# A change to a kernel

A Trainium2 kernel in Tile. Each change is traced through the code before it is run; then its result is given, and at the end why.

## The inputs

From the reference program:

~~~python
kernel_name = 'mk_gnn_resnorm_d1_gnn_r8_658456'
_drawn_inputs = setup_inputs
def setup_inputs(seed: int=0):
    np.random.seed(seed)
    _w = jnp.asarray
    def _rec_inputs():
        import jax
        import jax.numpy as jnp
        _gk = jax.random.key(seed)
        x = -0.0005121 + 1.001 * jax.random.normal(jax.random.fold_in(_gk, 1), (12500, 64), jnp.float32)
        src = jax.random.randint(jax.random.fold_in(_gk, 2), (400000,), 0, 12500, jnp.int32)
        dst = jnp.minimum((12500 * jax.random.uniform(jax.random.fold_in(_gk, 3), (400000,)) ** 2.0).astype(jnp.int32), 99999)
        _o = jnp.argsort(dst, stable=True)
        src = src[_o]
        dst = dst[_o]
        edge_attr_64 = -9.77346e-05 + 0.999888 * jax.random.normal(jax.random.fold_in(_gk, 12), (400000, 64), jnp.float32)
        return (x, src, dst, edge_attr_64)
    x, src, dst, edge_attr_64 = _rec_inputs()
    def _L0_gnn_setup():
        import jax, jax.numpy as jnp
        import numpy as np
        N_NODES = 6250
        N_EDGES = 100000
        NDIM_IN = 64
        EDIM = 64
        NDIM_OUT = 64
        key = jax.random.key(seed)
        ks = jax.random.split(key, 8)
        def xav(k, shape):
            fan_in, fan_out = (shape[0], shape[-1])
            std = np.sqrt(2.0) * np.sqrt(2.0 / (fan_in + fan_out))
            return jax.random.normal(k, shape, dtype=jnp.float32) * std
        return {'nfeats': jax.random.normal(ks[0], (N_NODES, NDIM_IN), dtype=jnp.float32), 'efeats': jax.random.normal(ks[1], (N_EDGES, EDIM), dtype=jnp.float32), 'W_ne': xav(ks[2], (NDIM_IN + EDIM, NDIM_OUT)), 'W_attn': xav(ks[3], (2 * NDIM_IN + EDIM, 1)), 'b_attn': jnp.zeros((1,), dtype=jnp.float32), 'W_out': xav(ks[4], (NDIM_IN + NDIM_OUT, NDIM_OUT)), 'src': jax.random.randint(ks[5], (N_EDGES,), 0, N_NODES, dtype=jnp.int64 if jax.config.jax_enable_x64 else jnp.int32), 'dst': jax.random.randint(ks[6], (N_EDGES,), 0, N_NODES, dtype=jnp.int64 if jax.config.jax_enable_x64 else jnp.int32)}
    _L0_gnn_all = _L0_gnn_setup()
    _L0_gnn_in = {k: v for k, v in _L0_gnn_all.items() if k in ('W_ne', 'W_attn', 'b_attn', 'W_out')}
    del _L0_gnn_all
    return {'x': x, 'src': src, 'dst': dst, 'edge_attr_64': edge_attr_64, 'L0_gnn_W_ne': _L0_gnn_in['W_ne'], 'L0_gnn_W_attn': _L0_gnn_in['W_attn'], 'L0_gnn_b_attn': _L0_gnn_in['b_attn'], 'L0_gnn_W_out': _L0_gnn_in['W_out']}
def setup_inputs(seed=0):
    import zlib
    import numpy as np
    out = dict(_drawn_inputs(seed))
    spreads = {}
    factors = {}
    for name, (base, spread) in spreads.items():
        noise = np.random.default_rng([zlib.crc32(name.encode()), seed]).standard_normal(out[name].shape)
        drawn = base * np.exp(spread * noise) if base else spread * noise
        out[name] = jnp.asarray(drawn.astype(out[name].dtype))
    for name, factor in factors.items():
        out[name] = (out[name] * factor).astype(out[name].dtype)
    return out
~~~

## The kernel

This version passes the check below. Parts that the changes do not touch are left out, as marked.

~~~python
from contextlib import ExitStack, nullcontext
import concourse.bass as bass
import concourse.tile as tile
from concourse import mybir
from concourse.bass import ds
from concourse.masks import make_identity
from concourse._compat import with_exitstack
F32 = mybir.dt.float32
I32 = mybir.dt.int32
AF = mybir.ActivationFunctionType
OP = mybir.AluOpType
AX = mybir.AxisListType
P = 128
# ... lines 14 to 23 left out
BIG = 6
# ... lines 25 to 41 left out
DBL = 4
HB = 4
RING = 2048
NBC = 4
LATE = 8.0
NOW = 2
STEPS = {"ends": 8, "tile0": (11, 14, 19, 24), "look0": 16, "look1": 21, "count2": 28, "count3": 33,
         "now": (37, 40, 43, 46), "edges": 48, "look": 51, "count": 54}
# ... lines 50 to 56 left out
def sorted_path(ctx, tc, x, dst, idx, edge, w_ne, w_attn, b_attn, w_out, out, flag):
    nc = tc.nc
    N, D = x.shape
    E = edge.shape[0]
    NB = (N + P - 1) // P
    NFULL = N // P
    TAIL = N - NFULL * P
# ... lines 64 to 67 left out
    within = "a destination is a node"
# ... lines 69 to 90 left out
    widths = [width(b0 + G) for b0, G in zip(starts, sizes)]
# ... lines 92 to 157 left out
    nc.vector.tensor_reduce(own, ident.rearrange("p (h n) -> p h n", n=ND), axis=AX.X, op=OP.add)
    node = const.tile([P, ND], F32, name="node")
    nc.vector.tensor_reduce(node, ident.rearrange("p (h n) -> p n h", n=ND), axis=AX.X, op=OP.add)
# ... lines 161 to 164 left out
    feats = loop.enter_context(tc.tile_pool(name="feats", bufs=ZB))
    tiny = loop.enter_context(tc.tile_pool(name="tiny", bufs=2))
    psum = loop.enter_context(tc.tile_pool(name="psum", bufs=2, space=bass.MemoryType.PSUM))
    def cut(bank, *widths):
        at, out_ = 0, []
# ... lines 170 to 175 left out
    slots, count_, alpha, win, ysum = cut(fixed, S, P, T * BG, SG * S, SG * T)
# ... lines 177 to 185 left out
    w_edge = w_edge.unsqueeze(1)
# ... lines 187 to 199 left out
        at = 0
# ... lines 201 to 205 left out
    def dense_places(srcs, fit):
# ... lines 207 to 215 left out
        def wide(a):
            return a.unsqueeze(1).to_broadcast([P, T, DG])
        nc.vector.tensor_tensor(slot_, ends_, wide(d0b[:, 0:DG]), op=OP.subtract)
        nc.vector.tensor_tensor(ends_, slot_, wide(fit[:, 0]), op=OP.add)
        nc.vector.tensor_reduce(fars[:, NK:NK + 1], ends_, axis=AX.XY, op=OP.max)
# ... lines 221 to 230 left out
        g0, G = starts[k], sizes[k]
# ... lines 232 to 243 left out
    def slots_of(k):
        g0, G = starts[k], sizes[k]
        drel = chunks.tile([P, T, BG], F32, name="drel", bufs=3)
        nc.vector.tensor_tensor(drel[:, :, 0:G], pp[:, :, 0:G],
                                d0b[:, g0:g0 + G].unsqueeze(1).to_broadcast([P, T, G]), op=OP.subtract)
# ... lines 249 to 251 left out
        nc.vector.tensor_reduce(fars[:, k:k + 1], drel[:, :, 0:G], axis=AX.XY, op=OP.max)
        nc.vector.tensor_scalar(fars[:, k:k + 1], fars[:, k:k + 1], 1.0 - widths[k], None, op0=OP.add)
        return drel
    def in_turn(loads):
        ahead_ = None
        for load in loads:
            if ahead_ is not None:
# ... lines 259 to 262 left out
    def edges(g0, n):
        ze = feats.tile([P, SG, T, D], F32, name="ze", bufs=2)
        whole = min(n, NG - 1 - g0)
        in_turn(nc.sync.dma_start(out=ze[:, a:min(a + HALF, whole)].rearrange("p g t f -> p g (t f)"),
                                  in_=edge[(g0 + a) * GE:(g0 + min(a + HALF, whole)) * GE, :].rearrange(
                                      "(g p t) f -> p g (t f)", p=P, t=T))
                for a in range(0, whole, HALF))
        if whole < n:
            nc.sync.dma_start(out=ze[0:RP, n - 1],
                              in_=edge[E - REST:E, :].rearrange("(p t) f -> p t f", t=T))
        return ze
    column = {}
    def columns_of(k):
        column[starts[k]] = chunks.tile([1, BS], I32, name="column", bufs=4)
        nc.sync.dma_start(out=column[starts[k]][:, 0:sizes[k]], in_=columns[starts[k]:starts[k] + sizes[k]].unsqueeze(0))
# ... lines 278 to 280 left out
    def gather(g0, n, srcs, b0, plain, probes=()):
        zx = feats.tile([P, SG, T, EW + D], F32, name="zx")
        for g in range(n):
            for t in range(T):
                r = RP if g0 + g == NG - 1 else P
                at = srcs[0:r, g0 + g - b0, t:t + 1]
                issued.append(nc.gpsimd.indirect_dma_start(
                    out=zx[0:r, g, t, 1:EW] if plain else zx[0:r, g, t, 0:EW], out_offset=None,
                    in_=x[:, :] if plain else table[:, :],
                    in_offset=bass.IndirectOffsetOnAxis(ap=at, axis=0)).ins)
                place = (g0 - b0 + g) * T + t
                if place in probes:
                    marks[(place + BEHIND) % (BS * T)] = look_at(zx, g, t)
                mark = marks.pop(place, None)
                if mark is not None:
                    tc.add_manual_dep(issued[-1], mark.name,
                                      mybir.DependencyInfo(mybir.DependencyClass.Sync, mybir.DependencyReason.DATA),
                                      reason="gathers in step with the products")
        return zx
# ... lines 300 to 305 stand in the diff
            a, b1 = max(g0, k * P), min(g0 + n, (k + 1) * P)
            by = nc.sync if b0 > DG else nc.scalar
            by.dma_start(out=wrow[:, a - g0:b1 - g0, :],
                              in_=wins[k][a - k * P:b1 - k * P, 0:Sk].unsqueeze(0).to_broadcast([P, b1 - a, Sk]))
        fetched[g0] = ze, wrow
    def rows_of(g0, n):
        assert g0 + n < NG or n == 1
        return RP if g0 + n == NG else P
    def scores(g0, n, zx, drel, b0, plain):
        b = g0 - b0
        r = rows_of(g0, n)
        Sk = widths[starts.index(b0)]
# ... lines 318 to 320 left out
        pr = feats.tile([P, SG, T, D], F32, name="pr", bufs=1)
        nc.vector.tensor_tensor(pr[0:r, 0:n], ze[0:r, 0:n],
                                w_edge[0:r].unsqueeze(1).to_broadcast([r, n, T, D]), op=OP.mult)
        nc.vector.tensor_reduce(ysum[0:r, 0:n], pr[0:r, 0:n], axis=AX.X, op=OP.add)
        if plain:
            nc.vector.tensor_tensor(pr[:, 0:n], zx[:, 0:n, :, 1:EW],
                                    w_src.unsqueeze(1).unsqueeze(1).to_broadcast([P, n, T, D]), op=OP.mult)
            nc.vector.tensor_reduce(zx[:, 0:n, :, 0], pr[:, 0:n], axis=AX.X, op=OP.add)
        nc.vector.tensor_tensor(ysum[0:r, 0:n], ysum[0:r, 0:n], zx[0:r, 0:n, :, 0], op=OP.add)
        hot = work.tile([P, SG, T, S], BF16, name="hot", bufs=HB)[:, :, :, 0:Sk]
        nc.vector.tensor_tensor(
            hot[0:r, 0:n], slots[0:r, 0:Sk].unsqueeze(1).unsqueeze(1).to_broadcast([r, n, T, Sk]),
            drel[0:r, :, b:b + n].rearrange("p t g -> p g t").unsqueeze(3).to_broadcast([r, n, T, Sk]),
            op=OP.is_equal)
        at = pr[:, :, :, 0:Sk]
        nc.vector.tensor_tensor(at[0:r, 0:n], hot[0:r, 0:n],
                                win[0:r, 0:n, 0:Sk].unsqueeze(2).to_broadcast([r, n, T, Sk]), op=OP.mult)
        sdst = tiny.tile([P, SG, T], F32, name="sdst")
        nc.vector.tensor_reduce(sdst[0:r, 0:n], at[0:r, 0:n], axis=AX.X, op=OP.add)
        nc.vector.tensor_tensor(yraw[0:r, :, b:b + n].rearrange("p t g -> p g t"), ysum[0:r, 0:n], sdst[0:r, 0:n], op=OP.add)
        return hot
    def dense_edges(g0, n, name, by_group):
        to = work.tile([P, EACH * T, D], F32, name=name, bufs=1)
        of = edge[g0 * GE:(g0 + n) * GE, :]
# ... lines 345 to 357 left out
    def look_loads(g0, n):
        many = nodes_of(g0)
        wrow = tiny.tile([P, EACH, NOD], F32, name="wrow_d", bufs=1)[:, :, 0:many]
        nc.sync.dma_start(out=wrow[:, 0:n], in_=wins[0][g0:g0 + n, 0:many].unsqueeze(0).to_broadcast([P, n, many]))
        return dense_edges(g0, n, "ed", True), wrow
    def look_row(g):
        row = work.tile([P, P * T], BF16, name="low_of", bufs=1)
        nc.sync.dma_start(out=row, in_=low_rows[g:g + 1].rearrange("g p t -> g (p t)").to_broadcast([P, P * T]))
        return row
    def big():
        return work.tile([P, P, T], F32, name="big", bufs=BIG)
    def look_turn(row):
        hot = big()
        flat_ = hot.rearrange("l p t -> l (p t)")
        nc.scalar.activation(flat_, row, AF.Square, bias=p_col)
# ... lines 373 to 377 left out
    def step(place):
        if at_hand[0] is not None:
# ... lines 380 to 387 left out
    def look_rows(g0, n, loads):
# ... lines 389 to 391 left out
        pr = feats.tile([P, SG, T, D], F32, name="pr", bufs=1)
        total = tiny.tile([P, 2, EACH, T], F32, name="total")[:, :, 0:n]
        nc.vector.tensor_tensor(pr[:, 0:n], ed[:, 0:n], w_edge.unsqueeze(1).to_broadcast([P, n, T, D]), op=OP.mult)
        nc.vector.tensor_reduce(total[:, 0], pr[:, 0:n], axis=AX.X, op=OP.add)
        at = pr[:, 0].rearrange("p t f -> p (t f)")[:, 0:n * T * many].rearrange("p (g t n) -> p g t n", g=n, n=many)
        nc.vector.tensor_tensor(at, slots[:, 0:many].unsqueeze(1).unsqueeze(1).to_broadcast([P, n, T, many]),
                                slot_[:, :, g0:g0 + n].rearrange("p t g -> p g t").unsqueeze(3).to_broadcast([P, n, T, many]),
                                op=OP.is_equal)
        nc.vector.tensor_tensor(at, at, wrow[:, 0:n].unsqueeze(2).to_broadcast([P, n, T, many]), op=OP.mult)
        nc.vector.tensor_reduce(total[:, 1], at, axis=AX.X, op=OP.add)
        y0 = kept_at(g0)
        nc.vector.tensor_tensor(y_dense[:, :, y0:y0 + n].rearrange("p t g -> p g t"), total[:, 0], total[:, 1], op=OP.add)
    def look_scores(g, found):
        pr = feats.tile([P, SG, T, D], F32, name="pr", bufs=1)
        hits = pr.rearrange("p g t f -> p (g t f)")[:, 0:T * NB].rearrange("p (t h) -> p t h", t=T)
        nc.vector.tensor_tensor(hits, count_[:, 0:NB].unsqueeze(1).to_broadcast([P, T, NB]),
                                high[:, :, g:g + 1].to_broadcast([P, T, NB]), op=OP.is_equal)
        nc.vector.tensor_tensor(hits, hits, found, op=OP.mult)
        picked = tiny.tile([P, T], F32, name="picked")
        nc.vector.tensor_reduce(picked, hits, axis=AX.X, op=OP.add)
        y = y_dense[:, :, kept_at(g)]
        nc.vector.tensor_tensor(y, y, picked, op=OP.add)
    def dense_counts(g):
        highs, lows = [], []
        wide = NB * min(FIT, nodes_of(g))
        for t in range(T):
            hi = big().rearrange("l p t -> l (p t)")[:, 0:wide]
            nc.scalar.activation(hi, places[:, 0:wide], AF.Square, bias=place[:, t, g:g + 1])
            nc.scalar.activation(hi, hi, AF.Relu, scale=-1.0, bias=1.0)
            lows.append(work.tile([P, P], F32, name="lows", bufs=LOWS))
# ... lines 422 to 427 left out
        for j in range(nodes_of(g) - FIT):
            at = wide + j * NB
            hi = big().rearrange("l p t -> l (p t)")[:, 0:T * NB].rearrange("l (t h) -> l t h", t=T)
            for t in range(T):
                nc.scalar.activation(hi[:, t], places[:, at:at + NB], AF.Square, bias=place[:, t, g:g + 1])
# ... lines 433 to 436 left out
    def dense_sum(g, to):
# ... lines 438 to 441 left out
        at = counts[:, :, ds(vs[0], n)]
        nc.vector.tensor_tensor(at, at, to.rearrange("p (h n) -> p h n", n=n), op=OP.add)
        for j in range(nodes_of(g) - FIT):
            at = counts[:, :, ds(vs[0] + FIT + j, 1)]
            nc.vector.tensor_tensor(at, at, more_nodes[j].unsqueeze(2), op=OP.add)
# ... lines 447 to 450 left out
        at = counts[:, :, ds(vs[0], 1)]
        nc.vector.tensor_scalar(at, at, fac, None, op0=OP.mult)
    def dense_weights(g0, n):
        many = nodes_of(g0)
        w = tiny.tile([P, T * EACH * NOD], F32, name="wd", bufs=1)[:, 0:T * EACH * many]
        w = w.rearrange("p (t g n) -> p t g n", t=T, n=many)
        for j in range(n):
            nc.vector.tensor_tensor(w[:, :, j], slots[:, 0:many].unsqueeze(1).to_broadcast([P, T, many]),
                                    slot_[:, :, g0 + j:g0 + j + 1].to_broadcast([P, T, many]), op=OP.is_equal)
            nc.vector.tensor_tensor(w[:, :, j], w[:, :, j],
                                    kept[:, :, kept_at(g0 + j):kept_at(g0 + j) + 1].to_broadcast([P, T, many]), op=OP.mult)
# ... lines 462 to 493 left out
    def node_pick(g0, pairs):
        pr = feats.tile([P, SG, T, D], F32, name="pr", bufs=1)
        mine = pr[:, 0]
        nc.vector.tensor_tensor(mine, pairs[:, 0:HC * D].rearrange("p (h f) -> p h f", f=D),
                                own.unsqueeze(2).to_broadcast([P, HC, D]), op=OP.mult)
        sums_ = work.tile([P, D], F32, name="sums_", bufs=1)
        nc.vector.tensor_reduce(sums_, mine.rearrange("p h f -> p f h"), axis=AX.X, op=OP.add)
# ... lines 501 to 508 left out
        at = accd[0:D, ds(node_of(g0), ND)]
        nc.vector.tensor_tensor(at, at, z, op=OP.add)
# ... lines 511 to 516 left out
    def turned(table_):
        line = tiny.tile([1, 2, P], F32, name="line", bufs=1)
# ... lines 519 to 522 left out
    def neighbours(k, d=None):
        g0, G = starts[k], sizes[k]
# ... lines 525 to 529 left out
        rows_ = [(0, g0, n)] if d is None else [(0, g0, n), (DO, begins[d], ROUNDS[d])]
        for to, g0, n in rows_:
            for h in range(HQ):
                r0 = 0
                if g0 == 0 and h == 0:
                    nc.sync.dma_start(out=d3[to:to + 1, 0:1], in_=outer)
                    nc.sync.dma_start(out=d3[to:to + 1, 1:P + 2], in_=dst[0:P + 1].unsqueeze(0))
# ... lines 537 to 541 left out
        if last:
            nc.sync.dma_start(out=d3[G - 1:G, 0:P + 1], in_=dst[E - P - 1:E].unsqueeze(0))
    def between(k):
# ... lines 545 to 547 left out
        nfar = tiny.tile([P, 1], F32, name="nfar")
# ... lines 549 to 551 left out
        same = rows.tile([P, P + 1], F32, name="same", bufs=2)
        nc.scalar.activation(same, step, AF.Relu, bias=1.0)
# ... lines 554 to 562 left out
    def lines_of(step, same, pen, mask):
        rw = tiny.tile([1, 4, P], F32, name="rw", bufs=1)
# ... lines 565 to 567 left out
    def softmax(k, about, carry, d=None, carry_d=None):
        G = sizes[k]
        first = carry is None
# ... lines 571 to 573 left out
        end_d = at_d + HQ * (0 if d is None else ROUNDS[d])
        assert d is None or G == BS
        step, same, pen, mask = about[0:4]
# ... lines 577 to 585 left out
        if carry_d is not None:
            nc.scalar.activation(top[:, at_d:at_d + 1], carry_d[0], AF.Copy)
        elif d is not None:
# ... lines 589 to 592 left out
        elif d and ROUNDS[d] < max(ROUNDS[:d]):
# ... lines 594 to 611 left out
        if d is not None:
            nc.vector.tensor_tensor_scan(top[:, at_d + 1:end_d + 1], rw[:, 0, of_d], ends[:, 0, of_d],
                                         top[:, at_d:at_d + 1] if carry_d is not None else FLOOR, OP.add, OP.max)
# ... lines 615 to 624 left out
        if meets:
            less = tiny.tile([1, 2], F32, name="over")
# ... lines 627 to 629 left out
        for i, came in ((0, carry), (at_d, carry_d)):
            if came is not None:
                over = tiny.tile([1, 2], F32, name="over")
# ... lines 633 to 644 left out
        if d is not None:
            nc.vector.tensor_tensor_scan(rts[:, of_d][:, ::-1], rw[:, 3, of_d][:, ::-1], ends[:, 1, of_d][:, ::-1],
                                         rts[:, end_d:end_d + 1] if meets else 0.0, OP.mult, OP.add)
            nc.vector.tensor_tensor_scan(den[:, at_d + 1:end_d + 1], rw[:, 2, of_d], ends[:, 0, of_d],
                                         den[:, at_d:at_d + 1] if carry_d is not None else 0.0, OP.mult, OP.add)
# ... lines 650 to 660 left out
        for c, (i, came) in enumerate(((0, carry), (at_d, carry_d))):
            if came is None:
# ... lines 663 to 666 left out
            part = tiny.tile([1, 1], F32, name="part")
            nc.vector.reciprocal(part, both_)
            keep = tiny.tile([1, 1], F32, name="keep")
            nc.scalar.activation(keep, part, AF.Copy, scale=den[:, i:i + 1])
            facs.append(ini[:, 2 + 2 * c:3 + 2 * c])
            to_col(facs[c], keep.to_broadcast([1, P]))
# ... lines 673 to 675 left out
        if meets:
            share_ = tiny.tile([1, 4], F32, name="share_")
# ... lines 678 to 682 left out
            to_col(ini[:, 3:4], share_[:, 3:4].to_broadcast([1, P]))
# ... lines 684 to 686 left out
    def weights(g0, n, hot, b0):
        b = g0 - b0
        Sk = widths[starts.index(b0)]
        r = rows_of(g0, n)
        w = work.tile([P, SG, T, S], F32, name="w", bufs=4)[:, :, :, 0:Sk]
        nc.vector.tensor_tensor(
            w[0:r, 0:n], hot[0:r, 0:n],
            alpha[0:r, :, b:b + n].rearrange("p t g -> p g t").unsqueeze(3).to_broadcast([r, n, T, Sk]),
# ... lines 695 to 711 left out
    def add_in(g0, n, pg, b0, fac):
        Sk = widths[starts.index(b0)]
        _, vs = nc.values_load_multi_w_load_instructions(
            column[b0][0:1, g0 - b0:g0 - b0 + n], engines=(EngineType.DVE,), min_val=0, max_val=RING - 1,
            skip_runtime_bounds_check_because=within)
        for g in range(n):
            if g == 0 and fac is not None:
# ... lines 719 to 725 left out
    before = ExitStack()
# ... lines 727 to 731 left out
    nc.scalar.dma_start(out=attn, in_=w_attn.rearrange("k o -> o k").to_broadcast([P, 3 * D]))
# ... lines 733 to 736 left out
    nc.scalar.dma_start(out=b_col, in_=b_attn.unsqueeze(0).to_broadcast([P, 1]))
# ... lines 738 to 743 left out
    for c0 in range(0, NB, CB):
        c1 = min(c0 + CB, NB)
        f1 = min(c1, NFULL)
        xt = xall[:, c0:c1, :]
        if c1 > NFULL:
            nc.vector.memset(xt[:, NFULL - c0:NB - c0, :], 0.0)
            nc.sync.dma_start(out=xt[0:TAIL, NFULL - c0, 1:EW], in_=x[NFULL * P:N, :])
# ... lines 751 to 760 left out
    nc.sync.dma_start(out=meet, in_=dst[DG * GE - 1:DG * GE + 1].unsqueeze(0))
# ... lines 762 to 770 left out
    with before:
        def window(k):
            nc.gpsimd.indirect_dma_start(
                out=wks[k], out_offset=None, in_=sdflat.rearrange("(r s) -> r s", s=S),
                in_offset=bass.IndirectOffsetOnAxis(ap=d0p[:, k:k + 1], axis=1))
        def dots(c0, c1, by, to):
            prod = pre.tile([P, 2 * CB, D], F32, name="prod")
            n = c1 - c0
            nc.vector.tensor_tensor(prod[:, :n, :], xall[:, c0:c1, 1:EW],
                                    by.unsqueeze(1).to_broadcast([P, n, D]), op=OP.mult)
            nc.vector.tensor_reduce(to, prod[:, :n, :], axis=AX.X, op=OP.add)
# ... lines 782 to 785 left out
        nc.scalar.dma_start(out=sdflat[NB * P:SD].unsqueeze(0), in_=zero)
# ... lines 787 to 789 left out
        with tc.manual_schedule(engines={EngineType.DVE, EngineType.Pool, EngineType.Activation, EngineType.PE, EngineType.SP}):
# ... lines 791 to 801 left out
            for g0, n in lots0[:2]:
                early[g0] = edges(g0, n)
# ... lines 804 to 828 left out
            for n, many in CHUNKS:
                chunked = [a.rearrange("o (c g) -> o c g", g=n) for a in (relf[:, at:at + n * many], d0f[:, at:at + n * many])]
                nc.vector.tensor_tensor(chunked[0], chunked[1], chunked[1][:, :, 0:1].to_broadcast([1, many, n]), op=OP.subtract)
# ... lines 832 to 837 left out
            nc.vector.tensor_reduce(fars[0:1, NK + len(spans):NK + len(spans) + 1], over_, axis=AX.X, op=OP.max)
# ... lines 839 to 841 left out
            nc.scalar.dma_start(out=columns.unsqueeze(0), in_=d0i)
# ... lines 843 to 863 left out
    work = loop.enter_context(tc.tile_pool(name="work", bufs=2))
# ... lines 865 to 867 left out
    def late_of(k):
        nc.vector.tensor_scalar(lates[:, k:k + 1], d0b[:, starts[k] + sizes[k] - 1:starts[k] + sizes[k]],
                                float(S - RING - zeroed[-1] * P), None, op0=OP.add)
    def raised():
        worst = tiny.tile([P, 4], F32, name="worst")
        bad = tiny.tile([P, 4], F32, name="bad")
        for i, (col, op) in enumerate(((fars, OP.max), (ups, OP.max), (lates, OP.max), (earlies, OP.min))):
            nc.vector.tensor_reduce(worst[:, i:i + 1], col, axis=AX.X, op=op)
        nc.vector.tensor_scalar(bad[:, 0:3], worst[:, 0:3], 0.0, None, op0=OP.is_gt)
        nc.vector.tensor_scalar(bad[:, 3:4], worst[:, 3:4], 0.0, None, op0=OP.is_lt)
        pbad = psum.tile([P, SG, P], F32, name="pg", bufs=4)[0:1, 0, 0:4]
        nc.tensor.matmul(pbad, ones_col, bad, start=True, stop=True)
        some = tiny.tile([1, 1], F32, name="some")
        nc.vector.tensor_reduce(some, pbad, axis=AX.X, op=OP.max)
        nc.vector.tensor_scalar(some, some, 1.0, None, op0=OP.min)
        nc.vector.tensor_copy(flag, some)
    def size_of(c0):
        return min(NBC, NB - c0)
# ... lines 886 to 888 left out
    def finish0(c0):
        pxt = psum.tile([P, NBC, P], F32, name="pg", bufs=4)
        for j in range(size_of(c0)):
            nc.tensor.transpose(pxt[0:D, j, :], xall[:, c0 + j, 1:EW], ident)
        return c0, pxt
    def finish1(c0, pxt):
        n = size_of(c0)
        assert n % 2 == 0
        xtt = work.tile([P, NBC // 2, P], F32, name="xtt", bufs=2)
# ... lines 898 to 901 left out
    def x_part(c0, xtt, po, opens):
        for j in range(0, size_of(c0), 2):
            nc.tensor.matmul(po[:, j:j + 2, :], xtt[:, j // 2, :], twice, start=opens and j == 0, stop=False,
# ... lines 905 to 910 left out
    def front(c0, xtt, po, opens):
        x_part(c0, xtt, po, opens)
        return c0, po
    def behind_front(c0, po):
        unwrap(c0)
        for j in range(size_of(c0)):
            nc.tensor.matmul(po[:, j, :], sums_of(c0, j), both, start=False, stop=True,
                             skip_group_check=True)
        return c0, po
    def finish2(c0, xtt):
        n = size_of(c0)
        unwrap(c0)
        po = psum.tile([P, NBC, P], F32, name="pg", bufs=4)[:, 0:n, 0:D]
        x_part(c0, xtt, po, True)
        for j in range(n):
            nc.tensor.matmul(po[:, j, :], sums_of(c0, j), both, start=False, stop=bool(c0), skip_group_check=True)
            if not c0:
                nc.tensor.matmul(po[:, j, :], acce[:, j * P:(j + 1) * P], edge_both, start=False, stop=True,
                                 skip_group_check=True)
# ... lines 930 to 936 stand in the diff
        if c0 == DBL:
            nc.vector.tensor_tensor(accd[:, 0:DN], accd[:, 0:DN], acc[:, 0:DN], op=OP.add)
            nc.vector.memset(acc[:, 0:DN], 0.0)
        if c0 and c0 * P + RING < N:
            nc.vector.memset(acc[:, a0:a0 + n * P], 0.0)
        if c0:
            zeroed.append(c0 + n)
# ... lines 944 to 965 stand in the diff
    for c0 in range(DBL, NB, NBC):
        share = min(1.0, (c0 + size_of(c0)) * P / N) ** 0.5
        need = E * share + LATE * (E * share * (1.0 - share)) ** 0.5 + GE / 4
        while k + 1 < len(sizes) and starts[k + 1] * GE < need:
            k += 1
        due[k].append(c0)
    with loop:
        carry = None
        done = []
        lots = [[(g0, min(SG, b0 + G - g0)) for g0 in range(b0, b0 + G, SG)] for b0, G in zip(starts, sizes)]
        for k, parts in enumerate(ENDS, len(sizes) - len(ENDS)):
            lots[k] = [(starts[k] + sum(parts[:i]), n) for i, n in enumerate(parts)]
        flat = [(g0, n, b0) for b0, lot in zip(starts, lots) for g0, n in lot]
        follows = {flat[i][0]: flat[i + 1] for i in range(len(flat) - 1)}
        sums = []
        def add_up(most=SG * BG):
            while sums and most:
                g0, n, pg, b0, fac = sums.pop(0)
                add_in(g0, n, pg, b0, fac)
                most -= 1
                k = starts.index(b0)
                if g0 + n == b0 + sizes[k]:
                    done.extend(due[k])
        later, behind = [], []
        def some_products():
            if later:
                k, g0, n, zx, w, b0, fac, g, pg = later[0]
                pg = bank(k) if pg is None else pg
# ... lines 994 to 996 left out
                if upto == n:
                    later.pop(0)
                    behind.append((g0, n, pg, b0, fac))
# ... lines 1000 to 1017 left out
        with tc.manual_schedule(engines={EngineType.PE, EngineType.DVE, EngineType.Activation, EngineType.SP, EngineType.Pool}):
# ... lines 1019 to 1028 left out
            ahead_of(*flat[0])
            turned_x, ready_x, open_ = finish0(DBL), None, None
            block0 = edges_of = chunk_of = opened = fac_d = summed = shared = None
            for k, G in enumerate(sizes):
                b0 = starts[k]
                final = k + 1 == len(sizes)
                srcs, drel = lists.pop(k), ready.pop(k)
                more = k + 2 < len(sizes)
                if more:
                    lists[k + 2] = listed(k + 2)
                    columns_of(k + 2)
                if k:
# ... lines 1041 to 1045 left out
                    resting = at_rest.pop(0) if at_rest and joined is None and len(alike(list(counting))) == len(counting) else None
                    assert resting is None or resting + 1 < DB or cleaned[-1] >= 2 * NBC
                if k + 1 < len(sizes):
                    neighbours(k + 1, resting)
                in_full[0] = G == BS
                if k == 1 or G < BS:
                    marks.clear()
                tiles = [ahead.pop(0) if ahead else gather(g0, n, srcs, b0, k == 0) for g0, n in lots[k][:3]]
                parts = []
                after = None
                for i, (g0, n) in enumerate(lots[k]):
# ... lines 1057 to 1063 stand in the diff
                        rows_ahead = [look_row(batch_looks[0])]
                    if joined is not None and i == 0:
                        nc.scalar.activation(yraw[:, :, DO:DO + ROUNDS[joined]], y_dense[:, :, kept_at(begins[joined]):kept_at(begins[joined]) + ROUNDS[joined]], AF.Copy)
                    if k == 0 and i == len(lots[k]) - 1:
                        for j in range(SOON, NW):
# ... lines 1069 to 1074 stand in the diff
                        if edges_of or batch_looks or chunk_of is not None:
                            shared = spare()
                        if edges_of:
                            summed = edge_products(*edges_of, shared)
                        late = MORE if chunk_of is not None else 0
                        chunk_was = chunk_of is not None
                        at_hand[0] = None if not summed else at_hand[0]
                        step(STEPS["edges"] + late)
                    parts.append((g0, n, tiles[i], hot))
                    if k and i == 1 and (batch_looks or batch_counts or joined is not None):
# ... lines 1085 to 1094 left out
                    if k and i == 2 and batch_looks:
                        look_rows(batch_looks[0], len(batch_looks), loads)
                    if k and i in (1, 2):
                        for g in batch_counts[i - 1:i] if i == 1 or len(batch_counts) > 3 else ():
                            open_counts.append(dense_counts(g))
                            if i == 1 and not late:
# ... lines 1101 to 1107 stand in the diff
                        about = lines_of(*about)
                        if turned_x:
                            ready_x, turned_x = finish1(*turned_x), None
                        if due[k] and not final:
                            nc.vector.tensor_scalar(earlies[:, k:k + 1], d0b[:, starts[k + 1]:starts[k + 1] + 1],
                                                    -float((due[k][-1] + size_of(due[k][-1])) * P), None, op0=OP.add)
                    if i == (0 if final else 1):
                        if more:
# ... lines 1116 to 1118 left out
                    if resolved_at is not None and not looks and not counting and not batch_counts and k >= resolved_at + 1:
                        if i == 1 and block0 is None:
                            block0 = finish0(0)
                        elif i == 2 and block0:
                            block0 = finish2(*finish1(*block0))
                        elif i == 3 and block0:
                            finish3(*block0)
# ... lines 1126 to 1133 stand in the diff
                        x1 = finish1(*finish0(c0))
                        fronts.append(front(*x1, pps[:, 3 * P:512].rearrange("p (j d) -> p j d", d=D), False))
# ... lines 1136 to 1141 stand in the diff
                        opened = node_pick(*opened)
                    if n == 0 and summed:
                        edge_sum(*summed)
                        summed = None
                    if seen:
                        look_scores(*seen.pop(0))
# ... lines 1148 to 1176 left out
                fac, joint, carry, carry_d = drawn(softmax(k, about, carry, joined, dense_carry if joined is not None else None), dense_step)
                if fac_d is not None and k > fac_at[1]:
# ... lines 1179 to 1182 left out
                if joined is not None:
                    d, dense_carry = joined, carry_d
                    nc.scalar.activation(kept[:, :, kept_at(begins[d]):kept_at(begins[d]) + ROUNDS[d]], alpha[:, :, DO:DO + ROUNDS[d]], AF.Copy)
                    if joint is not None:
                        assert fac_d is None
                        fac_d = tiny.tile([P, 1], F32, name="fac_c", bufs=1)
                        nc.scalar.activation(fac_d, joint, AF.Copy)
                        fac_at = (begins[d], k)
                    counting.extend(range(begins[d], begins[d + 1]))
                while later:
                    some_products()
# ... lines 1194 to 1199 stand in the diff
                if final:
                    for i, (g0, n, zx, w) in enumerate(lasts):
                        pg = bank(k)
                        products(k, pg, zx, w, range(n), rows_of(g0, n), n)
                        sums.append((g0, n, pg, b0, fac if i == 0 else None))
                    break
                add_up()
                edges_of = chunk_of = None
                if batch_counts:
                    edges_of = (batch_counts[0], len(batch_counts), rows_again,
                                dense_weights(batch_counts[0], len(batch_counts)))
                    if batch_counts[-1] + 1 in chunk_ends:
                        chunk_of = batch_counts[-1] + 1 - chunk_ends[batch_counts[-1] + 1]
# ... lines 1213 to 1215 left out
                if done and ready_x:
                    assert done.pop(0) == ready_x[0]
                    open_, ready_x = finish2(*ready_x), None
                if not ready_x and cleaned[-1] < NB:
                    turned_x = finish0(cleaned[-1])
                late_of(k)
                for i, (g0, n, zx, hot) in enumerate(parts):
                    w = weights(g0, n, hot, b0)
                    if i == 0:
                        while open_counts:
                            dense_sum(*open_counts.pop(0))
                        if fac_d is not None and fac_at[1] == k and fac_at[0] not in chunk_ends:
                            dense_keep(fac_at[0], fac_d)
                    if i < NOW:
# ... lines 1230 to 1233 left out
                        sums.append((g0, n, pg, b0, fac if i == 0 else None))
                    else:
                        later.append([k, g0, n, zx, w, b0, None, 0, None])
                if more:
                    ready[k + 2] = slots_of(k + 2)
            add_up()
            assert done == [c0 for c0, _ in fronts] and open_ is None
            for part in fronts:
                behind_front(*part)
        for part in fronts:
            finish3(*part, more=False)
def general_path(ctx, tc, x, dst, idx, edge, w_ne, w_attn, b_attn, w_out, out):
    nc = tc.nc
    N, D = x.shape
    E = edge.shape[0]
    NB = (N + P - 1) // P
    NFULL = N // P
    TAIL = N - NFULL * P
# ... lines 1252 to 1260 left out
    nc.sync.dma_start(out=attn, in_=w_attn.rearrange("k o -> o k").to_broadcast([P, 3 * D]))
    b_col = const.tile([P, 1], F32, name="b_col")
    nc.sync.dma_start(out=b_col, in_=b_attn.unsqueeze(0).to_broadcast([P, 1]))
# ... lines 1264 to 1268 left out
    w_edge = attn[:, 2 * D:3 * D].unsqueeze(1)
# ... lines 1270 to 1286 left out
    nc.vector.memset(xt[:, NFULL:NB, :], 0.0)
    nc.vector.memset(xt[:, :, D + 1:D + 2], 1.0)
    CB = 14
    with tc.tile_pool(name="pre", bufs=2) as pre:
        for c0 in range(0, NB, CB):
            c1 = min(c0 + CB, NB)
            f1 = min(c1, NFULL)
# ... lines 1294 to 1298 left out
            if c1 > NFULL:
                nc.sync.dma_start(out=xt[0:TAIL, NFULL, 0:D], in_=x[NFULL * P:N, :])
            for k, to in ((0, xt[:, c0:c1, D]), (1, st[:, c0:c1, 0])):
                prod = pre.tile([P, CB, D], F32, name="prod")
                nc.vector.tensor_tensor(
                    prod[:, :n, :], xt[:, c0:c1, 0:D],
                    attn[:, k * D:(k + 1) * D].unsqueeze(1).to_broadcast([P, n, D]), op=OP.mult)
                nc.vector.tensor_reduce(to, prod[:, :n, :], axis=AX.X, op=OP.add)
# ... lines 1307 to 1317 left out
    with tc.tile_pool(name="rng", bufs=1) as rng, \
            tc.tile_pool(name="rngp", bufs=1, space=bass.MemoryType.PSUM) as rngp:
# ... lines 1320 to 1331 left out
        if NG > NGF:
            nc.sync.dma_start(out=dg[rest:rest + 1, j1, :], in_=dst[E - GE:E].unsqueeze(0))
            n_last = rest + 1
        for op, to in ((OP.min, gmin), (OP.max, gmax)):
            nc.vector.tensor_reduce(to[:, 0:j1], dg[:, 0:j1, :], axis=AX.X, op=op)
            nc.vector.tensor_reduce(to[0:n_last, j1:j1 + 1], dg[0:n_last, j1:j1 + 1, :], axis=AX.X, op=op)
        pmin = rngp.tile([P, NJ, P], F32, name="pmin")
        pmax = rngp.tile([P, NJ, P], F32, name="pmax")
        for j in range(NJ):
            nc.tensor.transpose(pmin[:, j, :], gmin[:, j:j + 1].to_broadcast([P, P]), ident)
            nc.tensor.transpose(pmax[:, j, :], gmax[:, j:j + 1].to_broadcast([P, P]), ident)
        lo = rng.tile([P, 1], F32, name="lo")
        hi = rng.tile([P, 1], F32, name="hi")
        nc.vector.tensor_scalar(lo, part, float(P), None, op0=OP.mult)
# ... lines 1346 to 1358 left out
        nc.vector.tensor_reduce(last, mark, axis=AX.XY, op=OP.max)
        nc.vector.tensor_scalar(gno, gno, -1.0, float(NG + 1), op0=OP.mult, op1=OP.add)
        nc.vector.tensor_tensor(mark, met, gno, op=OP.mult)
        nc.vector.tensor_reduce(nfirst, mark, axis=AX.XY, op=OP.max)
# ... lines 1363 to 1386 left out
    work = ctx.enter_context(tc.tile_pool(name="work", bufs=2))
    tiny = ctx.enter_context(tc.tile_pool(name="tiny", bufs=4))
    def entries(psum, to):
        hit = tiny.tile([P, NSLOT], F32, name="hit")
# ... lines 1391 to 1395 left out
        grp = tiny.tile([1, NSLOT], F32, name="grp")
# ... lines 1397 to 1402 left out
    def load(i, u):
# ... lines 1404 to 1410 left out
        for t in range(T):
            nc.gpsimd.indirect_dma_start(
                out=ring[u][:, t, D:AW], out_offset=None, in_=table[:, :],
                in_offset=bass.IndirectOffsetOnAxis(ap=ring_idx[u][:, t:t + 1], axis=0))
    def scores(psum, i):
# ... lines 1416 to 1418 left out
        dcol = tiny.tile([P, T], F32, name="dcol")
        nc.vector.tensor_scalar(dcol, xi[:, T:2 * T], blkbase[:, ds(b, 1)], None, op0=OP.subtract)
        pd = psum.tile([P, T, P], F32, name="pd")
        for t in range(T):
            nc.tensor.transpose(pd[:, t, :], dcol[:, t:t + 1].to_broadcast([P, P]), ident)
        pen = work.tile([P, T, P], F32, name="pen")
        nc.scalar.activation(pen, pd, AF.Abs, bias=negslot, scale=FAR)
        prod = work.tile([P, T, D], F32, name="prod")
        nc.vector.tensor_tensor(prod, z[:, :, 0:D], w_edge.to_broadcast([P, T, D]), op=OP.mult)
        s = tiny.tile([P, T], F32, name="s")
        nc.vector.tensor_reduce(s, prod, axis=AX.X, op=OP.add)
        nc.vector.tensor_tensor(s, s, z[:, :, 2 * D], op=OP.add)
        psc = psum.tile([P, T, P], F32, name="psc")
        for t in range(T):
            nc.tensor.transpose(psc[:, t, :], s[:, t:t + 1].to_broadcast([P, P]), ident)
        return b, pd, pen, psc
    def maxima(b, pd, pen, psc):
        m = work.tile([P, T, P], F32, name="m")
        gm = tiny.tile([P, 1], F32, name="gm")
# ... lines 1438 to 1441 left out
        y = tiny.tile([P, 1], F32, name="y")
        nc.vector.tensor_tensor(y, gm, sb[:, 0:1], op=OP.add)
        top = tiny.tile([P, 1], F32, name="top")
        nc.vector.scalar_tensor_tensor(top, y, SLOPE, y, op0=OP.mult, op1=OP.max)
        nc.vector.tensor_tensor(top, top, sb[:, 2:3], op=OP.max)
        bias = tiny.tile([P, 3], F32, name="bias")
# ... lines 1448 to 1450 left out
        low = work.tile([P, T, P], F32, name="low")
        nc.scalar.activation(low, m, AF.Exp, bias=bias[:, 1:2], scale=SLOPE)
        corr = tiny.tile([P, 1], F32, name="corr")
        nc.scalar.activation(corr, bias[:, 2:3], AF.Exp)
        return low, corr
    def weights(psum, pd, low):
        w = work.tile([P, T, P], F32, name="w")
# ... lines 1458 to 1461 left out
        wt = work.tile([P, T, P], F32, name="wt")
# ... lines 1463 to 1472 left out
    with tc.tile_pool(name="psum", bufs=2, space=bass.MemoryType.PSUM) as psum:
# ... lines 1474 to 1479 left out
        with tc.For_i(0, n_items, U):
            nc.vector.tensor_scalar(kk, kk, float(U), None, op0=OP.add)
            entries(psum, ent_next)
            with tc.manual_schedule():
                ahead = scores(psum, 0)
                weighed = summed = None
                for i in range(U):
# ... lines 1487 to 1491 left out
                    if summed is not None:
# ... lines 1493 to 1495 left out
                    if weighed is not None:
# ... lines 1497 to 1501 left out
    with tc.tile_pool(name="fin", bufs=2) as fin, \
            tc.tile_pool(name="finp", bufs=2, space=bass.MemoryType.PSUM) as finp:
        NBC = 4
        for c0 in range(0, NB, NBC):
            n = min(NBC, NB - c0)
# ... lines 1507 to 1526 left out
            po = finp.tile([P, NBC, D], F32, name="po")
# ... lines 1528 to 1539 left out
            sq = fin.tile([P, NBC, D], F32, name="sq")
# ... lines 1541 to 1588 left out
        held = np.full(full * GE - (n - GE), -1, dst.dtype)
        last = np.concatenate([held, dst[full * GE:]])
        parts.append(np.concatenate([src[n - GE:].reshape(1, P, T), last.reshape(1, P, T)], axis=2))
    return np.ascontiguousarray(np.concatenate(parts, axis=0))
# ... lines 1593 to 1619 left out
~~~

## The check

Each version is built for the chip and then run in the instruction-level simulator with its race detector on. The run must end, and the outputs must be finite and agree with the reference within bounds. A version can fail by a data race, a semaphore race, a deadlock, NaN or inf, wrong values, a read of memory that it has not written, or a refusal by the build. The simulator fills memory that was never written with NaN and refuses most reads of bytes that still belong to an earlier tile. Tile gives a tile its slot at its first write; tiles of one tag take their slots in the order in which the code first writes them, while other ready work may be reordered; a deadlock over slots is found when the kernel is built.

## Change 1, to the kernel above

~~~diff
--- before.py
+++ after.py
@@ -300,6 +300,10 @@
     fetched, early = {}, {}
     def ahead_of(g0, n, b0):
         Sk = widths[starts.index(b0)]
+        if g0 not in early and b0 == starts[-1]:
+            m = follows[g0][1]
+            joint_ = edges(g0, n + m)
+            early[g0], early[g0 + n] = joint_[:, 0:n], joint_[:, n:n + m]
         ze = early.pop(g0) if g0 in early else edges(g0, n)
         wrow = tiny.tile([P, SG, S], F32, name="wrow")[:, :, 0:Sk]
         for k in range(g0 // P, (g0 + n - 1) // P + 1):
@@ -930,7 +934,7 @@
         if c0:
             cleaned.append(c0 + n)
         return c0, po
-    def finish3(c0, po, more=True):
+    def centred(c0, po):
         n = size_of(c0)
         nf = min(n, NFULL - c0)
         a0 = c0 * P % RING
@@ -944,22 +948,30 @@
         nc.vector.scalar_tensor_tensor(po, po, 0.0, xall[:, c0:c0 + n, 1:EW], op0=OP.max, op1=OP.add)
         mean = tiny.tile([P, NBC], F32, name="mean")[:, 0:n]
         nc.vector.tensor_reduce(mean, po, axis=AX.X, op=OP.add)
-        nc.vector.scalar_tensor_tensor(po, mean.unsqueeze(2).to_broadcast([P, n, D]), -1.0 / D, po, op0=OP.mult, op1=OP.add)
+        yo = work.tile([P, NBC, D], F32, name="yo", bufs=2)
+        nc.vector.scalar_tensor_tensor(yo[:, 0:n, :], mean.unsqueeze(2).to_broadcast([P, n, D]), -1.0 / D, po, op0=OP.mult, op1=OP.add)
         sq = feats.tile([P, SG, T, D], F32, name="pr", bufs=1)[:, 0]
-        nc.scalar.activation(sq[:, 0:n, :], po, AF.Square)
-        var = tiny.tile([P, NBC], F32, name="var")[:, 0:n]
-        nc.vector.tensor_reduce(var, sq[:, 0:n, :], axis=AX.X, op=OP.add)
+        nc.scalar.activation(sq[:, 0:n, :], yo[:, 0:n, :], AF.Square)
+        return c0, yo, sq, tiny.tile([P, NBC], F32, name="var")[:, 0:n]
+    def spread_of(c0, yo, sq, var):
+        nc.vector.tensor_reduce(var, sq[:, 0:size_of(c0), :], axis=AX.X, op=OP.add)
+    def scaled(c0, yo, sq, var, more=False):
+        n = size_of(c0)
+        nf = min(n, NFULL - c0)
         nc.scalar.activation(var, var, AF.Sqrt, scale=1.0 / D, bias=eps_col)
         if more:
             nc.scalar.activation(scrap_row[:, 0:1], ones_row[:, 0:1], AF.Exp)
         nc.vector.reciprocal(var, var)
-        yo = work.tile([P, NBC, D], F32, name="yo", bufs=2)
-        nc.vector.tensor_tensor(yo[:, 0:n, :], po, var.unsqueeze(2).to_broadcast([P, n, D]), op=OP.mult)
+        nc.vector.tensor_tensor(yo[:, 0:n, :], yo[:, 0:n, :], var.unsqueeze(2).to_broadcast([P, n, D]), op=OP.mult)
         if nf:
             nc.sync.dma_start(out=out[c0 * P:(c0 + nf) * P, :].rearrange("(b p) f -> p b f", p=P),
                               in_=yo[:, 0:nf, :])
         if n > nf:
             nc.scalar.dma_start(out=out[NFULL * P:N, :], in_=yo[0:TAIL, n - 1, :])
+    def finish3(c0, po, more=True):
+        parts_ = centred(c0, po)
+        spread_of(*parts_)
+        scaled(*parts_, more=more)
     cleaned, zeroed = [0], [0]
     due = [[] for _ in sizes]
     k = 0
@@ -1057,7 +1069,7 @@
                     if i == 3:
                         tiles.append(ahead.pop(0) if ahead else
                                      gather(g0, n, srcs, b0, k == 0, () if G < BS else PROBES[-2:] if chunk_was else PROBES[3:] if len(batch_counts) > 3 or batch_counts and nodes_of(batch_counts[0]) > FIT else PROBES))
-                    if g0 in follows:
+                    if g0 in follows and not (final and i == 1):
                         ahead_of(*follows[g0])
                     if k and i == 0 and batch_looks:
                         loads = look_loads(batch_looks[0], len(batch_looks))
@@ -1068,7 +1080,11 @@
                         for j in range(SOON, NW):
                             m = min(P, NG - j * P)
                             nc.sync.dma_start(out=wins[j][0:m, :], in_=wks[j][0:m])
+                    if final and i == 1 and open_:
+                        spread_of(*open_)
                     hot = scores(g0, n, tiles[i], drel, b0, k == 0)
+                    if final and i == 0:
+                        ahead_of(*flat[flat.index((g0, n, b0)) + 2])
                     if i == 0:
                         if chunk_of is not None:
                             opened = node_products(chunk_of)
@@ -1101,7 +1117,9 @@
                                 step(STEPS["count"])
                     if i == 3 and batch_counts:
                         rows_again = dense_edges(batch_counts[0], len(batch_counts), "ep", False)
-                    if open_ and i == (0 if final or chunk_of is not None else 1):
+                    if final and i == 0 and open_:
+                        open_ = centred(*open_)
+                    elif open_ and i == (0 if chunk_of is not None else 1) and not final:
                         finish3(*open_)
                         open_ = None
                     if i == 0:
@@ -1126,8 +1144,6 @@
                             block0 = ()
                     if final and i == 1:
                         assert block0 == ()
-                        late_of(k)
-                        raised()
                         fronts = [front(*ready_x, pps[:, 0:NBC * D].rearrange("p (j d) -> p j d", d=D), True)]
                         c0 = ready_x[0] + NBC
                         assert NB - NBC // 2 <= c0 < NB
@@ -1136,6 +1152,9 @@
                 node_z = None
                 def dense_step(n):
                     nonlocal opened, summed, resolved_at, node_z
+                    if n == 1 and final:
+                        late_of(k)
+                        raised()
                     if n == 0:
                         step(STEPS["ends"])
                     if n == 0 and opened:
@@ -1194,6 +1213,9 @@
                 if final:
                     nc.scalar.activation(scrap_row[:, 0:1], ones_row[:, 0:1], AF.Sqrt)
                     lasts = [(g0, n, zx, weights(g0, n, hot, b0)) for g0, n, zx, hot in parts]
+                    if open_:
+                        scaled(*open_)
+                        open_ = None
                 assert not seen and (not final or not open_counts)
                 sums.extend(behind)
                 behind.clear()
~~~

### Trace

1. The hunks, in order.
 - `ahead_of`: in the last block, one `ze` tile (tag "ze", 2 slots) holds two lots, filed as two views in `early`.
 - `finish3` is split into `centred`, `spread_of` and `scaled`. `yo` (tag "yo", 2) now takes the centred value and is scaled in place. `sq` keeps tag "pr" (1 slot), and `var` gets its tile in `centred`.
 - Final block: the look-ahead at i = 1 is dropped, and one two lots on is added after `scores` of lot 0. `spread_of(*open_)` goes before `scores` at i = 1.
 - The `finish3(*open_)` call site: final uses `centred` at i = 0.
 - `late_of(k)` and `raised()` (PSUM tag "pg", 4 slots) move from i = 1 to `dense_step(1)`.
 - `scaled(*open_)` runs after the final weights.

2. Which lots does `ahead_of` serve, and each exactly once? Call the final lots L0 to L3. The last lot of the preceding block calls `ahead_of(*follows[g0])` for L0: it is not in `early` and `b0 == starts[-1]`, so `edges(g0, n + m)` is issued and both halves are filed. At final i = 0 `follows` gives L1, which pops its half. After `scores(L0)`, `flat.index((g0, n, b0)) + 2` gives L2, which issues the second joint load. At i = 1 the call is skipped. At i = 2 `follows` gives L3, which pops. With four lots each is fetched once, before its own `scores`. A lot count of three would make `follows[g0]` fail at L2, and two lots wider than SG together would overrun the tile. `ENDS` is left out. The structure of at most four lots (`lots[k][:3]` plus i == 3) suits an even split, and no printed line shows an odd count.

3. Does the joint load fill the bytes read? In `edges` `whole = min(n, NG - 1 - g0)` uses the joint count. For L2+L3 ending at NG, `whole` is n − 1, and the tail goes to `ze[0:RP, n - 1]`, which is the last index. `rows_of` asserts that the tail lot has one group, so the view `joint_[:, n:n + m]` has that group at its index 0. `scores` reads only `ze[0:r, 0:n]`, with r = RP for it. All bytes read are written.

4. Can the two `ze` slots deadlock? Let the preceding block's last lot hold slot A. J01 takes slot B, which the lot before it released after its `scores`. J23 is first written after `scores(L0)` has been traced; it needs slot A, whose last reader is `scores` of the preceding block's last lot, already earlier in the DVE order. J01 is still held for L1, which is two live tiles, no more. `wrow` (2 slots): w0 in one and w1 in the other, the latter taken before `scores(L0)` as before. w2 waits for L0's reader, already issued; w3 at i = 2 waits for L1's. No wait points forward.

5. The split epilogue. `scalar_tensor_tensor(yo[:, 0:n, :], mean..., -1.0 / D, po, ...)` has one PSUM tensor input, `po`, and a broadcast SBUF `mean`, so it keeps the one-PSUM-input rule of the Trainium skill's PSUM page. Output is fp32 in SBUF. Square reads `yo[:, 0:n, :]`, all written. `var` is written whole by `spread_of` before Sqrt reads it. The in-place multiply reads and writes identical elements: the operands coincide rather than being shifted, so no element is taken after another's overwrite. Both output DMAs read `yo` after it. The value is (po − mean)/std, the same formula.

6. Is `sq` overwritten before the reduction? It occupies the single "pr" slot. In final i = 0 `centred` comes after `scores(L0)`, which used "pr" and is finished with it. The next printed "pr" writer is `scores(L1)`, and `spread_of(*open_)` is placed just before it, so the slot's reader precedes the new writer on DVE. Printed calls between are `lines_of`, `finish1` and `earlies`, none of which takes "pr". `look_scores` and `node_pick` sit in `dense_step`, later. A stretch after i = 0 is left out; the printed part shows no conflict.

7. `yo` is held from i = 0 to the post-softmax `scaled`. Other users are `finish3(*open_)` in earlier blocks, `finish3(*block0)`, already done since `assert block0 == ()` holds at i = 1, and `finish3(*part, more=False)` after the block. So one slot is held and one is free. "mean" and "var" have two slots each and no intervening user. `open_` is a two-tuple only until i = 0, then the four-tuple that `spread_of` and `scaled` take; the `elif` is barred by `not final`. `open_` is None before the final assert, because `scaled` precedes the `break`.

8. ACT table order: final `scaled` uses `more=False`, after the Sqrt warm-up on `scrap_row`. The Exp work of the softmax is already past. The Trainium skill's ScalarE page says that a pass puts a load before every activation needing one, so values do not depend on this order.

9. `raised()` at n == 1. `fars` column k was written by `slots_of(k)`, `earlies` at i = 0 of earlier blocks, `lates` by earlier `late_of` and now `late_of(k)`; `zeroed[-1]` is not changed in between by printed lines. Later placement only gives the inputs more time. Does `dense_step(1)` happen? `drawn` is left out; it takes `dense_step`, whose tests are `n == 0` plus unconditional work, so it is called with successive counts.

10. Does `pbad` find a "pg" slot there? Its PE write must not wait on an `add_in` that DVE issues after `raised`'s reduce. Live banks may include the pending `later` or `behind` pairs, at most two lots from the previous block with NOW = 2 of four. `open_`'s `po` is free after `centred`, and the `pxt` of both `finish1` calls is consumed by then. The two NOW banks are freed by `add_up(most)`, some of whose in-loop calls are left out. If all four were still live this would hang. However `finish0(c0)` at final i = 1 takes a "pg" tile, and `block0` takes tiles from i = 1 to 3 in other blocks, which implies that slots are released within the loop. No printed line makes a fifth live tile.

11. Weighing. The riskiest new access is `sq` in the single "pr" slot across iterations, closed by `spread_of(*open_)` ahead of `scores`. Next come the hidden `ENDS` pairing and the "pg" occupancy at `dense_step(1)`, either of which would stop the build. The printed lines lead to neither, so the forecast is a pass.

Verdict before the run: it passes the check (chance of passing: 77 in 100).

### Result

The version passed the check.

## Why change 1 passed

A near version deadlocked:

~~~text
DeadlockException: Deadlock detected!
Tile pr_29591 (needed by I-29592, InstTensorTensor from kernel.py::326) is waiting for a slot of tag 'pr' (without tag= or offset=, a tile's tag is its name) of pool 'feats' (bufs=1); all of that tag's slots are held by pr_29580.
If the tiles on a line above must be live at the same time, raise bufs= for their tag or give some of them another tag.
  line 1638, in kernel: with tile.TileContext(nc) as tc:
~~~

From that version to this one:

~~~diff
--- before.py
+++ after.py
@@ -1081,4 +1081,6 @@
                             m = min(P, NG - j * P)
                             nc.sync.dma_start(out=wins[j][0:m, :], in_=wks[j][0:m])
+                    if final and i == 1 and open_:
+                        spread_of(*open_)
                     hot = scores(g0, n, tiles[i], drel, b0, k == 0)
                     if final and i == 0:
@@ -1118,6 +1120,4 @@
                     if final and i == 0 and open_:
                         open_ = centred(*open_)
-                    elif final and i == 1 and open_:
-                        spread_of(*open_)
                     elif open_ and i == (0 if chunk_of is not None else 1) and not final:
                         finish3(*open_)
~~~

The easiest place to break was the single `pr` slot. `centred` allocates `sq` with `name="pr", bufs=1` in the final block at i = 0, and its last reader is now the separate `spread_of`: `nc.vector.tensor_reduce(var, sq[:, 0:size_of(c0), :], axis=AX.X, op=OP.add)`. The next lot's `scores` allocates another `pr` and first writes it with a `tensor_tensor` multiply. What keeps this right is `if final and i == 1 and open_:` / `spread_of(*open_)` standing before `hot = scores(...)`, so the old tile's reader comes first in the DVE order and the slot can be released.

The near version called `spread_of` in an `elif` after `scores` at i = 1. The multiply in `scores` then waited for the slot held by `sq`, while the reduce that would release it came later in the same scheduled DVE order. The message fits: `pr_29591`, needed by an `InstTensorTensor`, waits for tag `pr` (bufs=1), held by `pr_29580`. Its `kernel.py::326` is the first multiply in `scores`: line 322 of the kernel above, moved down by the four lines added in `ahead_of`. The message does not say what `pr_29580` is, but the differing lines move nothing but `spread_of`, the last reader of `sq`, and moving it removes the deadlock, so the held tile is `sq`. That the tag has one slot comes from the message and from the `bufs=1` in the tile calls (the pool itself is opened with `bufs=ZB`); that a slot stays held until the last access to its tile is how Tile releases tiles.

On a chip. No chip run of this version is shown, and a pass in the simulator leaves that open.

The trace in hindsight. The forecast was right. Step 6 decided it: the `sq` reader precedes the next "pr" writer on DVE.

Step 5's "the same formula" is loose but leaves the value unchanged, since `eps_col` stays in the Sqrt. Step 9 says of `dense_step` "`n == 0` plus unconditional work"; the printed body also tests `n == 1 and final`, the new condition itself, and its calling rests on the left-out `drawn`. Step 10 says `block0` takes tiles "from i = 1 to 3 in other blocks", which is false for "pg": only the i == 1 and i == 2 branches take such a tile, in `finish0` and `finish2`, and the i == 3 branch calls `finish3`, which takes none. The slot release is inferred, in part from left-out lines. Step 2's four-lot count rests on left-out `ENDS`. The pass settles the `ENDS` and "pg" doubts for the build; that `drawn` calls `dense_step(1)` stays unprinted.

To carry over. When an epilogue is split across loop iterations under a manual engine order, check that the last reader of each tile in a one-slot tag is written before the next tile of that tag is first written.
